# A change to a kernel

A Trainium2 kernel in raw Bass. Each change is traced through the code before it is run; then its result is given, and at the end why.

## The inputs

From the reference program:

~~~python
kernel_name = 'mk_conv_attn_hybrid_d4_conv_nchw128_r4_69c72a'
~~~

The reference program's inputs, by name, type and shape:

~~~text
x: float32 [4, 32, 16, 16]
L0_conv_wq: float32 [4, 32]
L0_conv_bq: float32 [4]
L0_conv_wk: float32 [4, 32]
L0_conv_bk: float32 [4]
L0_conv_wv: float32 [32, 32]
L0_conv_bv: float32 [32]
L0_conv_gamma: float32 [1]
L1_conv_gn_weight: float32 [32]
L1_conv_gn_bias: float32 [32]
L1_conv_w1: float32 [64, 32]
L1_conv_b1: float32 [64]
L1_conv_w2: float32 [32, 64]
L1_conv_b2: float32 [32]
L2_attn_Wq: float32 [32, 32]
L2_attn_Wk: float32 [32, 32]
L2_attn_Wv: float32 [32, 32]
L2_ffn_sigma: float32 [16]
L2_ffn_phi: float32 [1024, 16]
L2_ffn_M_u: float32 [4, 3, 32, 32]
L2_ffn_M_phi_plus: float32 [4, 16, 32, 32]
L2_ffn_M_phi_minus: float32 [4, 16, 32, 32]
L2_ffn_log_weights: float32 [4]
L2_ffn_gumbel: float32 [4]
L3_attn_mask: bool [4, 1024]
L3_attn_wq_w: float32 [512, 32]
L3_attn_wq_b: float32 [512]
L3_attn_wk_w: float32 [512, 32]
L3_attn_wk_b: float32 [512]
L3_attn_wv_w: float32 [512, 32]
L3_attn_wv_b: float32 [512]
L3_attn_dense_w: float32 [32, 512]
L3_attn_dense_b: float32 [32]
L3_ffn_router_w: float32 [32, 8]
L3_ffn_router_b: float32 [8]
L3_ffn_expert_w: float32 [8, 32, 32]
L3_ffn_expert_b: float32 [8, 32]
~~~

## The kernel

This version passes the check below. Parts that the changes do not touch are left out, as marked.

~~~python
from contextlib import ExitStack
import numpy as np
import concourse.bass as bass
from concourse import mybir
B, C, HW = 4, 32, 16
N = HW * HW
P = 128
NH = N // P
PAD = HW + 2
KN = 9
HEADS = 16
HG = HEADS // 4
KF = 16
NRES = 4
NE = 8
XA = 2 * C
KV = XA + 2
TAPS = 3
PH = 4
NA = N // PH
F32 = mybir.dt.float32
BF16 = mybir.dt.bfloat16
F16 = mybir.dt.float16
DQ = C // 8
ALU = mybir.AluOpType
ACT = mybir.ActivationFunctionType
AX = mybir.AxisListType.X
MAGIC = 12582912.0
MASKED = -1e30
TAP_SCALE = 1024.0
# ... lines 31 to 35 left out
TROWS = C // PH
TBLK = TROWS * N
LAGS = NA // 8
# ... lines 39 to 43 left out
def places(parts):
    at, out = 0, {}
    for name, width in parts.items():
        out[name] = (at, at + width)
        at += width
    return out, at
# ... lines 50 to 53 left out
WQ, WK, WE, WR, W3S = 0, 512, 1024, 1024 + NE * C, 1024 + NE * C + NE
def build(nc, x, w0, cols, c1, c2, c3, wqkv2, wmlp1, wmlp2, wmlp2t, mstu, phi, mu,
          wva, dwbd, kone, w3, c4, out):
    with ExitStack() as ctx:
        def sb(name, shape, dt=F32):
            return ctx.enter_context(nc.sbuf_tensor(name, shape, dt))
        sems = {}
        def s(name):
            if name not in sems:
                sems[name] = ctx.enter_context(nc.semaphore(name))
            return sems[name]
# ... lines 65 to 83 left out
        def part(tile, table, name):
            return tile[:, table[name][0]:table[name][1]]
        ident = part(c1_sb, P1, "ident")
# ... lines 87 to 94 left out
        seld = part(c4_sb, P4, "seld")
        sely = part(c4_sb, P4, "sely")
        selyc = part(c4_sb, P4, "selyc")
        eps = part(c4_sb, P4, "eps")
# ... lines 99 to 154 left out
        wl = sb("wl", [P, 40])
# ... lines 156 to 172 left out
        xa = sb("xa", [P, NH, B, XA])
        ee = pT[:, :, :, :].rearrange("p b h n -> p b (h n)")
        qf = big[:, 0:HG * B * N].rearrange("p (g b n) -> p g b n", g=HG, b=B)
        kf = big[:, HG * B * N:2 * HG * B * N].rearrange("p (b h n) -> p b h n", b=B, h=NH)
        w2h = sb("w2h", [P, HEADS, KV])
        kxt = sb("kxt", [P, B // 2, 512])
        kvd = sb("kvd", [P, B, HG, KV])
        ksb = sb("ksb", [P, B * HG, 32])
        dcs = prod[:, 0:4, :, :].rearrange("p b h n -> p b (h n)")
        ycs = prod[:, 4:6, :, :].rearrange("p b h n -> p b (h n)")
        den = sb("den", [P, NH, B * HEADS])
        r3 = sb("r3", [P, NH, B, 64], BF16)
        rT = sb("rT", [P, 2, N], BF16)
# ... lines 186 to 188 left out
        xst = sb("xst", [P, NH * B, 4, C], F16)
        xs = sb("xs", [P, NH, B, P], F16)
        whi = sb("whi", [P, W3S], F16)
        wst = sb("wst", [P, W3S], F16)
        lg = sb("lg", [P, NH * B, NE])
        lm = sb("lm", [P, NH * B])
# ... lines 195 to 197 left out
        x_out = sb("x_out", [P, N])
        ps = ctx.enter_context(nc.psum_tensor("ps", [P, 8, 512], F32))
        def bank(i, lo=0, hi=512):
            return ps[:, i, lo:hi]
        sc_bank = ps[:, 0:4, :].rearrange("p b (h n) -> p b h n", h=NH)
        turned_sums = bank(5, 0, N).rearrange("p (h n) -> p h n", h=NH)
        gpair_ps = bank(5, 256, 257)
        rank8_ps = bank(4, 256, 256 + NH * B * NE).rearrange("p (g e) -> p g e", e=NE)
        rank_ps = bank(4, 256, 328).rearrange("p (h n) -> p h n", h=NH)
        ptc = bank(7, 256, 512).rearrange("p (h n) -> p h n", h=NH)
        pt = ps[:, 0:4, :].rearrange("p b (k n) -> p (b k) n", k=4).rearrange("p (k h) n -> p k h n", h=NH)
        turned0 = (4, 0, 1, 2)
        turned = (4, 7, 0, 1)
        nbr = [(dy, dx) for dy in (-1, 0, 1) for dx in (-1, 0, 1)]
        around = ((1, 0), (0, 1), (1, 1), (1, -1))
        spread_order = (0, 1, 2, 3, 6, 4, 5, 7)
        pt_order = (0, 1, 2, 3, 6, 7, 4, 5)
        tap_banks = (5, 7, 2, 6)
        def tap_bank(n):
            return bank(tap_banks[n]).rearrange("p (a q x) -> p a q x", a=LAGS, q=PH)
        def tap_column(g):
            return tap_bank(g // 2)[:, :, :, LAGS * (g % 2):LAGS * (g % 2) + LAGS]
        def new_taps(k, n):
            return gtap[:, k, :, PH:2 * PH, 2 * n:2 * n + 2, :].rearrange("p a q g b -> p a q (g b)")
        def shifted(tile, dy, dx):
            return tile[:, 1 + dy:1 + dy + HW, 1 + dx:1 + dx + HW]
        def compact(dy, dx, h):
            return y3[:, 1 + dx, 1 + dy + 8 * h:9 + dy + 8 * h, :].rearrange("p r c -> p (r c)")
        def sums_of(n):
            return turned_sums[:, :, C:4 * C].rearrange("p h (q n) -> p h q n", q=3)[:, :, :, 3 * B * n:3 * B * n + 3 * B]
        def by_row(tile):
            return tile[:, :, :].rearrange("p h (q n) -> p h q n", q=3)
        def by_half(tile):
            return tile[:, :].rearrange("p (h r n) -> p h r n", h=NH, r=2)
        def flat(tile):
            return tile[:, :, :].rearrange("p h n -> p (h n)")
# ... lines 234 to 253 left out
        def stack_banks(nth):
            return (7, 6) if nth == 1 else (0, 1)
        def full(t):
            return t[tuple(slice(None) for _ in t.shape)]
        block = ctx.enter_context(nc.Block())
        @block.sync
        def _(sp):
            for name, group in loads:
                for dst, src in group:
                    sp.dma_start(full(dst), src).then_inc(s(name), 16)
            sp.wait_ge(s("taps_low"), 4)
            for part_rows, parts in ((range(1), (0, 1)), (range(1, PH), (0,)), (range(1, PH), (1,))):
# ... lines 266 to 277 left out
        def _(pool):
# ... lines 279 to 281 left out
            def step(ins):
                pool_count[0] += 1
                ins.then_inc(s("pool_step"), 1)
                pool.wait_ge(s("pool_step"), pool_count[0])
# ... lines 286 to 292 left out
            pool.wait_ge(s("in_b"), landed["in_b"])
            g.tensor_scalar(ident_neg[:, :], ident, -1.0, None, ALU.mult).then_inc(s("filled"), 1)
            pool.wait_ge(s("in_mu"), landed["in_mu"])
            pool.wait_ge(s("tap_weight"), 1)
# ... lines 297 to 304 left out
            g.memset(r3[:, :, :, :], 0.0).then_inc(s("filled"), 1)
            g.tensor_copy(ident_bf[:, :], ident).then_inc(s("filled"), 1)
            g.tensor_copy(ident_hf[:, :], ident).then_inc(s("filled"), 1)
            for h in range(NH):
                g.tensor_copy(xa[:, h, :, C - 1], col[:, COL_COS + h:COL_COS + h + 1].broadcast_to([P, B]))
                g.tensor_copy(xa[:, h, :, XA - 1], col[:, COL_SIN + h:COL_SIN + h + 1].broadcast_to([P, B])
                              ).then_inc(s("filled"), 1)
            g.tensor_scalar(ident_bn[:, :], ident, -1.0, None, ALU.mult).then_inc(s("filled"), 1)
            pool.wait_ge(s("in_c"), landed["in_c"])
            g.tensor_copy(rank9_bf[:, :], part(c2_sb, P2, "rank9")).then_inc(s("filled"), 1)
# ... lines 315 to 346 left out
        def _(act):
            a = nc.scalar
            step_count = [0]
            def step(ins):
                step_count[0] += 1
                ins.then_inc(s("act_step"), 1)
                act.wait_ge(s("act_step"), step_count[0])
            def ln_tail(nth, center_ps, var_ps):
                act.wait_ge(s("ln_center"), nth)
                a.activation(sq[:, :], center_ps, ACT.Square).then_inc(s("ln_sq"), 1)
                if nth == 1:
                    act.wait_ge(s("w2_ps"), 2)
                    a.activation(w2_sb[:, :], bank(7, 384, 384 + P), ACT.Copy, scale=float(C) ** -0.5).then_inc(s("w2"), 1)
                act.wait_ge(s("ln_var"), nth)
                act.wait_ge(s("eps_ready"), 1)
                step(a.activation(rstd[:, :], var_ps, ACT.Ln, bias=wl[:, 31:32]))
                a.activation(rstd[:, :], rstd[:, :], ACT.Exp, scale=-0.5).then_inc(s("ln_rstd"), 1)
            def token_rstd(nth, centred):
                a.activation(sq4[:, :, :], centred, ACT.Square).then_inc(s("sq4"), 1)
                act.wait_ge(s("var4"), nth)
                step(a.activation(rs4[:, :], rs4[:, :], ACT.Ln, scale=1.0 / C, bias=wl[:, 31:32]))
                a.activation(rs4[:, :], rs4[:, :], ACT.Exp, scale=-0.5).then_inc(s("rs4"), 1)
            def stack_high(nth):
                for h in range(NH):
# ... lines 371 to 379 left out
                a.activation(xs[:, 0, 0:nb, :].rearrange("p b n -> p (b n)"),
                             bank(stack_banks(nth)[0]).bitcast(F16)[:, 0:P * nb], ACT.Copy).then_inc(s("xs_a"), 1)
            def taps_high(n):
                act.wait_ge(s("tap_ps"), n + 1)
                a.activation(new_taps(0, n), tap_bank(n), ACT.Copy
                             ).then_inc(s("taps_high"), 1)
            def taps_low(n):
                act.wait_ge(s("tap_rest"), n + 1)
                a.activation(new_taps(1, n), tap_bank(n), ACT.Copy
                             ).then_inc(s("taps_low"), 1)
            def taps_late():
                early, now = gtap[:, 0, :, 0:PH, :, :], gtap[:, 0, :, PH:2 * PH, :, :]
                act.wait_ge(s("taps_high"), 4)
                a.activation(early[:, :, :, :, 1:LAGS], now[:, :, :, :, 0:LAGS - 1], ACT.Copy)
                a.activation(early[:, 1:LAGS, :, :, 0], now[:, 0:LAGS - 1, :, :, LAGS - 1], ACT.Copy).then_inc(s("high_late"), 1)
            for name, group in first_loads:
                for dst, src in group:
                    act.dma_start(full(dst), src).then_inc(s(name), 16)
            a.preload_act_table_set("natural_log_exp_and_others")
            act.wait_ge(s("in_cols"), landed["in_cols"])
            a.activation(wl[:, 16:17], col[:, COL_SIGMA:COL_SIGMA + 1], ACT.Ln).then_inc(s("sig"), 1)
            act.wait_ge(s("sig"), 1)
            a.activation(wl[:, 17:18], wl[:, 16:17], ACT.Exp, scale=0.25).then_inc(s("sig"), 1)
            act.wait_ge(s("lmax"), 1)
            a.activation(wl[:, 4:8], wl[:, 0:4], ACT.Exp, bias=wl[:, 8:9]).then_inc(s("lexp"), 1)
            act.wait_ge(s("qk0"), 2)
            a.activation(k0[:, :], bank(7, 0, N), ACT.Identity, bias=col[:, COL_BK:COL_BK + 1]).then_inc(s("k0"), 1)
            act.wait_ge(s("v_ps"), 1)
            a.activation(vtok[:, :, :, :].rearrange("p h b c -> p (h b c)"), bank(5, 0, N), ACT.Copy).then_inc(s("v"), 1)
            act.wait_ge(s("gbv"), 1)
            a.activation(xg[:, :], x_cl[:, :], ACT.Identity, bias=wl[:, 30:31]).then_inc(s("xg"), 1)
            act.wait_ge(s("phases"), 1)
            act.wait_ge(s("tap_weight"), 1)
            a.activation(phim[:, :], phi_sb[:, :], ACT.Copy, scale=wl[:, 14:15]).then_inc(s("phim"), 1)
            for b in range(B):
                act.wait_ge(s("nmax0"), b + 1)
                for h in range(NH):
                    ins = a.activation(pr[:, b, N * h:N * h + N], sc_bank[:, b, h, :], ACT.Exp,
                                       bias=nmax[:, h, b:b + 1], accum_out=psum[:, h, b:b + 1])
                ins.then_inc(s("p0"), 1)
            act.wait_ge(s("pT0_ps"), 4)
# ... lines 421 to 426 left out
            act.wait_ge(s("eps_ready"), 1)
            step(a.activation(rs[:, 0:1], st2[:, 1:2], ACT.Ln, bias=wl[:, 31:32]))
            a.activation(rs[:, 1:2], rs[:, 0:1], ACT.Exp, scale=-0.5).then_inc(s("gn_rstd"), 1)
            act.wait_ge(s("in_c"), landed["in_c"])
            act.wait_ge(s("gn_rstd"), 1)
# ... lines 432 to 447 left out
            step(a.activation(flat(nt), flat(n2), ACT.Ln, scale=float(2 ** 40)))
            a.activation(flat(rn), flat(nt), ACT.Exp, scale=-0.5, bias=wl[:, 29:30]).then_inc(s("rn0"), 1)
            act.wait_ge(s("cnt"), 2)
            a.activation(cnt_bf[:, :], cnt[:, :], ACT.Identity, bias=wl[0:B, 32:33]).then_inc(s("cnt_bf"), 1)
            taps_low(3)
            act.wait_ge(s("sim"), 1)
            act.wait_ge(s("gpair_ps"), 1)
            step(a.activation(gmu[:, 3:4], gpair_ps, ACT.Ln, bias=wl[:, 31:32]))
            a.activation(flat(wts), flat(sim), ACT.Exp).then_inc(s("simexp"), 1)
            step(a.activation(gmu[:, 4:5], gmu[:, 3:4], ACT.Exp, scale=-0.5))
            step(a.activation(gmu[:, 5:6], gmu[:, 4:5], ACT.Copy, scale=col[:, COL_GNW:COL_GNW + 1]))
            step(a.activation(gmu[:, 6:7], gmu[:, 5:6], ACT.Copy, scale=rs[:, 1:2]))
            a.activation(gy[:, :].rearrange("p (r c) -> p r c", c=HW), shifted(yp, 0, 0), ACT.Identity,
                         scale=gmu[:, 6:7], bias=col[:, COL_GNB:COL_GNB + 1]).then_inc(s("gy"), 1)
            taps_late()
            act.wait_ge(s("w2_ps"), 1)
            a.activation(cw2_sb[:, :, :].rearrange("p j n -> p (j n)"), bank(7, 0, 2 * P), ACT.Copy).then_inc(s("w2"), 1)
            act.wait_ge(s("hid_ps"), 1)
            act.wait_ge(s("in_e"), landed["in_e"])
            a.activation(hid[:, 0, :], bank(4, 0, N), ACT.Relu, bias=col[:, COL_B1:COL_B1 + 1]).then_inc(s("hid_a"), 1)
            ln_tail(1, bank(6, 0, N), bank(6, 256, 512))
            act.wait_ge(s("v_ps"), 2)
            a.activation(vtok[:, :, :, :].rearrange("p h b c -> p (h b c)"), bank(7, 0, N), ACT.Copy).then_inc(s("v"), 1)
            for b in range(B):
                act.wait_ge(s("nmax2"), b + 1)
                for h in range(NH):
                    ins = a.activation(pr[:, b, 128 * h:128 + 256 * h], bank(b, 128 * h, 128 + 256 * h), ACT.Exp,
                                       bias=nmax[:, h, b:b + 1], accum_out=psum[:, h, b:b + 1])
                ins.then_inc(s("p2"), 1)
            act.wait_ge(s("pT2_ps"), 4)
            a.activation(pT[:, 3, 1, 0:128], bank(2, 0, 128), ACT.Copy).then_inc(s("pT_b"), 1)
            act.wait_ge(s("rex_ps"), 2)
            a.activation(rgt[:, :], bank(5, 0, N), ACT.Copy).then_inc(s("rgt"), 1)
            ln_tail(2, bank(3, 0, N), bank(3, 256, 512))
            act.wait_ge(s("u4_ps"), 2)
            a.activation(u4[:, 0, :, :].rearrange("p b (h a) -> p h b a", h=2),
                         bank(7, 0, 256).rearrange("p (h b a) -> p h b a", h=2, b=B), ACT.Copy).then_inc(s("u4"), 1)
            act.wait_ge(s("w3"), 1)
            a.activation(whi[:, :], w3_sb[:, :], ACT.Copy, scale=col[:, COL_WS:COL_WS + 1]).then_inc(s("whi"), 1)
            act.wait_ge(s("tc_ps"), 1)
            token_rstd(1, bank(6, 0, N).rearrange("p (g c) -> p g c", c=C))
            stack_high(1)
            for t in range(16):
                act.wait_ge(s("qk3_ps"), t + 1)
                if t >= 4:
                    act.wait_ge(s("qk3"), t - 3)
                a.activation(ee[:, t % 4, :], bank(t % 4), ACT.Exp, bias=wl[:, 28:29]).then_inc(s("qk3_exp"), 1)
                if t in (7, 11):
                    p = (t - 7) // 4
                    act.wait_ge(s("kxt_ps"), p + 1)
                    a.activation(kxt[:, p, :], bank(4 + p), ACT.Copy).then_inc(s("kxt"), 1)
                if t in (13, 15):
                    p = (t - 13) // 2
                    act.wait_ge(s("kvd_ps"), p + 1)
                    for e in range(2):
                        a.activation(kvd[:, 2 * p + e, :, :], bank(6 - 2 * p + e, 0, HG * KV).rearrange("p (g n) -> p g n", g=HG),
                                     ACT.Copy).then_inc(s("kvd"), 1)
            for bp in range(2):
                act.wait_ge(s("rT_ps"), 2 * bp + 2)
                a.activation(rT[:, bp, :], bank(6 + bp, 0, 128).bitcast(BF16), ACT.Copy).then_inc(s("rT"), 1)
            act.wait_ge(s("rb_ps"), 3)
            a.activation(rbs[:, 0, :], bank(2), ACT.Copy).then_inc(s("rb_sb"), 1)
            act.wait_ge(s("rb_ps"), spread_order.index(6) + 1)
            a.activation(rbs[:, 1, :], bank(2), ACT.Copy).then_inc(s("rb_sb"), 1)
            act.wait_ge(s("tc_ps"), 2)
            token_rstd(2, bank(4, 0, N).rearrange("p (g c) -> p g c", c=C))
            stack_high(2)
            act.wait_ge(s("lx0"), 1)
            a.activation(lx[:, :, :], lx[:, :, :], ACT.Exp).then_inc(s("lexp"), 1)
            act.wait_ge(s("fin_ps"), 1)
            a.activation(by_half(x_out)[:, :, 0, :], bank(6, 0, 128).rearrange("p (h n) -> p h n", h=NH), ACT.Copy
                         ).then_inc(s("x_out"), 1)
        @block.vector
        def _(dve):
            v = nc.vector
            chain_count = [0]
            def small(ins):
                chain_count[0] += 1
                ins.then_inc(s("small"), 1)
                dve.wait_ge(s("small"), chain_count[0])
            def ln_apply(nth, k, out_ap):
                dve.wait_ge(s("ln_rstd"), nth)
                v.tensor_tensor(out_ap, bank(k, 0, N), rstd[:, :], ALU.mult).then_inc(s("ln_xln"), 1)
# ... lines 531 to 547 left out
            def stack_second(nth):
                dve.wait_ge(s("xs_ps"), 2 * nth)
                for h, b0, b1 in ((1, 0, 2), (0, 2, 4), (1, 2, 4)) if nth == 1 else ((1, 0, 4),):
                    if h == 0:
                        dve.wait_ge(s("xs_a"), 1)
                    v.tensor_copy(xs[:, h, b0:b1, :].rearrange("p b n -> p (b n)"),
                                  bank(stack_banks(nth)[h]).bitcast(F16)[:, P * b0:P * b1]).then_inc(s("xs_b"), 1)
            v.memset(wl[:, 31:32], 1e-5)
            v.memset(wl[:, 29:30], 20.0 * LN2)
# ... lines 557 to 564 left out
            small(v.tensor_reduce(wl[:, 9:10], wl[:, 4:8], AX, ALU.add))
            small(v.reciprocal(wl[:, 10:11], wl[:, 9:10]))
            soft, hard, mix = wl[:, 4:8], wl[:, 0:4], wl[:, 20:24]
            small(v.tensor_scalar(soft, soft, wl[:, 10:11], None, ALU.mult))
# ... lines 569 to 586 left out
            for b in range(B):
                if b == 3:
                    dve.wait_ge(s("p0"), B)
                    v.reciprocal(psum[:, :, :], psum[:, :, :]).then_inc(s("prob"), 1)
                dve.wait_ge(s("pT0_ps"), b + 1)
                cols_b = 2 * N if b < 3 else N
# ... lines 593 to 642 left out
            def compare(d):
                v.tensor_tensor(ge[:, d - 1, :, 0:(KN - d) * B], near[:, :, 0:(KN - d) * B], near[:, :, d * B:KN * B],
                                ALU.is_ge).then_inc(s("ge"), 1)
# ... lines 646 to 692 left out
            for b in range(B):
                if b == 3:
                    dve.wait_ge(s("p2"), B)
                    v.reciprocal(psum[:, :, :], psum[:, :, :]).then_inc(s("prob"), 1)
                dve.wait_ge(s("pT2_ps"), b + 1)
                cols_b = 384 if b < 3 else N
# ... lines 699 to 716 left out
            dve.wait_ge(s("whi"), 1)
            v.scalar_tensor_tensor(out=wst[:, :], in0=w3_sb[:, :], scalar=col[:, COL_WL:COL_WL + 1], in1=whi[:, :],
                                   op0=ALU.mult, op1=ALU.add).then_inc(s("wst"), 1)
            dve.wait_ge(s("w2h_ps"), 1)
            w2p = bank(1).rearrange("p (h e) -> p h e", h=HEADS)
            v.tensor_scalar(w2h[:, :, 0:C], w2p, col[:, COL_MCOS:COL_MCOS + 1], None, ALU.mult)
            v.tensor_scalar(w2h[:, :, C:2 * C], w2p, col[:, COL_MSIN:COL_MSIN + 1], None, ALU.mult)
            v.tensor_copy(w2h[:, :, XA:KV], kone_sb[:, None, :].broadcast_to([P, HEADS, 2])).then_inc(s("w2h"), 1)
            dve.wait_ge(s("segm"), 1)
            dve.wait_ge(s("y_ps"), 1)
# ... lines 727 to 732 left out
                        bank(1, 0, N).rearrange("p (h r e) -> p h r e", h=2, r=PH)).then_inc(s("ych"), 1)
            dve.wait_ge(s("ych"), 1)
            v.tensor_tensor(t3[:, :], t2[:, :], ych[:, :], ALU.add).then_inc(s("t3"), 1)
            normalise_stack(1, bank(6, 0, N).rearrange("p (g c) -> p g c", c=C))
            stack_second(1)
            dve.wait_ge(s("filled"), filled["ksb"])
            def key_sums(bp):
                v.tensor_tensor(ksb[:, 2 * HG * bp:2 * HG * bp + 2 * HG, 0:8].rearrange("p g (k t) -> p g k t", t=2),
                                kvd[:, 2 * bp:2 * bp + 2, :, XA:KV].rearrange("p b g t -> p (b g) t")[
                                    :, :, None, :].broadcast_to([P, 2 * HG, 4, 2]),
                                col[:, None, COL_KVM:COL_KVM + 4, None].broadcast_to([P, 2 * HG, 4, 2]), ALU.mult
                                ).then_inc(s("ksb"), 1)
            for t in range(16):
                dve.wait_ge(s("qk3_exp"), t + 1)
                if t < 8:
                    dst, z, e = kf[:, 2 * (t // 4) + t % 2, t // 2 % 2, :], bank(t % 4), ee[:, t % 4, :]
                else:
                    g0 = 2 * (t % 2)
                    dst = qf[:, g0:g0 + 2, (t - 8) // 2, :]
                    z = bank(t % 4).rearrange("p (g n) -> p g n", g=2)
                    e = ee[:, t % 4, :].rearrange("p (g n) -> p g n", g=2)
                v.scalar_tensor_tensor(out=dst, in0=e, scalar=1.0, in1=z, op0=ALU.min, op1=ALU.max
                                       ).then_inc(s("qk3"), 1)
                if t == 13:
                    dve.wait_ge(s("kvd"), 2)
                    key_sums(0)
            dve.wait_ge(s("kvd"), 4)
            key_sums(1)
            dve.wait_ge(s("in_g"), landed["in_g"])
            def den_by_place(bp):
                dve.wait_ge(s("den_ps"), bp + 1)
                v.tensor_tensor(dcs[:, 2 * bp:2 * bp + 2, :], bank(6 + bp).rearrange("p (b n) -> p b n", b=2),
                                csd[:, None, :].broadcast_to([P, 2, N]), ALU.mult).then_inc(s("dcs"), 1)
            def den_parts(bp):
                dve.wait_ge(s("dent_ps"), bp + 1)
                dv = den[:, :, 2 * HEADS * bp:2 * HEADS * bp + 2 * HEADS]
                db = dv.rearrange("p h (b k) -> p h b k", b=2)
                parts = [r3[:, :, 2 * bp:2 * bp + 2, HEADS * k:HEADS * k + HEADS] for k in range(3)]
                v.reciprocal(dv, bank(bp, 0, 4 * HEADS).rearrange("p (h k) -> p h k", h=NH)
                             ).then_inc(s("r3"), 1)
                dve.wait_ge(s("r3"), 2 * bp + 1)
                small(v.tensor_copy(parts[0], db))
                small(v.tensor_tensor(db, db, parts[0], ALU.subtract))
                small(v.tensor_copy(parts[1], db))
                v.tensor_tensor(parts[2], db, parts[1], ALU.subtract).then_inc(s("r3"), 1)
            def scale_queries(t):
                dve.wait_ge(s("rb_ps"), spread_order.index(t) + 1)
                b, gp = 2 * (t // 4) + t % 2, t // 2 % 2
                dst = qf[:, 2 * gp:2 * gp + 2, b, :]
                v.tensor_tensor(dst, dst, bank(t % 4).rearrange("p (g n) -> p g n", g=2), ALU.mult).then_inc(s("qs"), 1)
            dve.wait_ge(s("filled"), filled["r3"])
            for bp in range(2):
                den_by_place(bp)
            for bp in range(2):
# ... lines 787 to 797 left out
            def compare(d):
                v.tensor_tensor(ge4[:, d - 1, :, 0:NE - d], lg[:, :, 0:NE - d], lg[:, :, d:NE], ALU.is_ge
                                ).then_inc(s("ge4"), 1)
# ... lines 801 to 813 left out
            small(v.tensor_reduce(lm[:, :], lx[:, :, :], AX, ALU.add))
            small(v.reciprocal(lm[:, :], lm[:, :]))
            small(v.tensor_tensor(lx[:, :, :], lx[:, :, :], lm[:, :, None].broadcast_to([P, NH * B, NE]), ALU.mult))
            dve.wait_ge(s("exp_ps"), 1)
# ... lines 818 to 828 left out
        def _(pe):
            t = nc.tensor
            def keep_clock(n, free):
                for _ in range(n):
                    t.matmul(bank(free), ones_bf[:, 0:P], ones_bf[:, :], start=True, stop=True)
            def strip(tile, b, lo=0, hi=N, rows=32):
                return tile[32 * b:32 * b + rows, lo:hi]
            def ln_variance(nth, k):
                pe.wait_ge(s("ln_sq"), nth)
                t.matmul(bank(k, 256, 512), meanw, sq[:, :], start=True, stop=True, skip_group_check=True
                         ).then_inc(s("ln_var"), 1)
            def spread_sums(k):
                for h in range(NH):
                    for b in range(B):
                        mm = t.matmul(ps[32 * b:32 * b + 32, k, 128 * h:128 * h + 128],
                                      psum[:, h, b:b + 1].broadcast_to([P, C]), ident, start=(h == 0), stop=True,
                                      tile_position=(0, 32 * b), skip_group_check=True)
                mm.then_inc(s("rex_ps"), 1)
            def turn_stack(nth):
                for h in range(NH):
                    pe.wait_ge(s("x_low"), 2 * nth - 1 + h)
                    pe.wait_ge(s("x_high"), 2 * nth - 1 + h)
                    for b in range(B):
                        g = B * h + b
                        mm = t.transpose(bank(stack_banks(nth)[h]).bitcast(F16)[:, 128 * b:128 * b + 128],
                                         xst[:, g, :, :].rearrange("p k c -> p (k c)"), ident_hf[:, :])
                    mm.then_inc(s("xs_ps"), 1)
                pe.wait_ge(s("xs_a"), nth)
            def centre_tokens(src, last):
                for h in range(NH):
                    mm = t.matmul(bank(6, 128 * h, 128 * h + 128), src[:, 128 * h:128 * h + 128], center,
                                  start=(h == 0 and not last), stop=last, skip_group_check=True)
                if last:
                    mm.then_inc(s("tc_ps"), 1)
            pe.wait_ge(s("filled"), filled["ones_bf"])
            keep_clock(8, 0)
            pe.wait_ge(s("in_x"), landed["in_x"])
            pe.wait_ge(s("in_w0"), landed["in_w0"])
            for k in range(2):
                t.matmul(bank(4 + 3 * k, 0, N), w0_sb[:, k, :], x_cl[:, :], start=True, stop=True
                         ).then_inc(s("qk0"), 1)
            for h in range(NH):
                mm = t.matmul(bank(5, 128 * h, 128 * h + 128), x_cl[:, 128 * h:128 * h + 128], w0_sb[:, 2, :],
# ... lines 872 to 881 left out
            def tap_half(g):
                t.matmul(tap_column(g), mstu_sb[:, 128 * g:128 * g + 128],
                         phim[:, :].rearrange("p (q a b) -> p a q b", q=PH, a=LAGS), start=(g % 2 == 0), stop=False, skip_group_check=True)
            def tap_product(n):
                for g in (2 * n, 2 * n + 1):
                    tap_half(g)
            def tap_recent(n):
                t.matmul(tap_bank(n)[:, 0, 0:TAPS, 0::LAGS], ident,
                         mumix[:, 6 * n:6 * n + 6].rearrange("p (g l) -> p l g", g=2), start=False, stop=False,
                         skip_group_check=True).then_inc(s("tap_ps"), 1)
            def tap_rest(n):
                pe.wait_ge(s("taps_high"), n + 1)
                t.matmul(tap_bank(n), ident_neg[:, :], new_taps(0, n),
                         start=False, stop=True, skip_group_check=True).then_inc(s("tap_rest"), 1)
# ... lines 896 to 899 left out
            def turn0(b):
                pe.wait_ge(s("p0"), b + 1)
                for m in range(NH):
                    for h in range(NH):
                        k, lo = (3, 128 * h) if b == 3 and m == 1 else (turned0[b], 256 * m + 128 * h)
                        mm = t.transpose(bank(k, lo, lo + 128),
                                         pr[:, b, N * h + 128 * m:N * h + 128 * m + 128], ident)
                mm.then_inc(s("pT0_ps"), 1)
            def attend0(b, m):
                return t.matmul(ps[32 * b:32 * b + 32, 6, 0:N], vtok[:, m, b, :], pT[:, b, m, :],
                                start=(m == 0), stop=(m == 1), tile_position=(0, 32 * b), skip_group_check=True)
            tap_half(0)
            for b in range(3):
                tap_half(b + 1)
                if b == 0:
                    keep_clock(2, 6)
                turn0(b)
            pe.wait_ge(s("pT0"), 2)
# ... lines 918 to 941 left out
            def laplace(n):
                dy, dx = ((0, 0), (0, 1), (0, -1), (1, 0), (-1, 0))[n]
                rows, cols = slice(max(0, -dy), HW - max(0, dy)), slice(max(0, -dx), HW - max(0, dx))
                src = yp[:, 1 + rows.start + dy:1 + rows.stop + dy, 1 + cols.start + dx:1 + cols.stop + dx]
                dst = ps[0:C, 4, 0:N].rearrange("p (r c) -> p r c", c=HW)[:, rows, cols]
                mm = t.matmul(dst, lap_rs[:, 0:C] if n == 0 else lap_rs[:, C:2 * C], src, start=(n == 0), stop=(n == 4), tile_position=(0, 0),
                              skip_group_check=True)
                if n == 4:
                    mm.then_inc(s("lap_ps"), 1)
            def channel_sum(n, k, src):
                q, j = 1 + k // 3, 3 * n + k % 3
                return t.matmul(ps[C * q:C * q + C, 4, 0:N], slide_rs[:, C - B - B * j:2 * C - B - B * j], src,
                                start=(n == 0 and k % 3 == 0), stop=(n == 1), tile_position=(0, C * q),
                                skip_group_check=True)
# ... lines 956 to 966 left out
            def neighbour_dot(n, back):
                dy, dx = around[n]
                pe.wait_ge(s("prod"), n + 1)
                k = 3 * (dy + 1) + dx + 1
                if back:
                    return channel_sum(1, 8 - k, shifted(pd[:, n, :, :], -dy, -dx))
                return channel_sum(1, k, shifted(pd[:, n, :, :], 0, 0))
# ... lines 974 to 991 left out
            def neighbour(i):
                dy, dx = nbr[i + (i > 3)]
                for h in range(NH):
                    mm = t.transpose(pt[:, i, h, :], compact(dy, dx, h), ident)
                mm.then_inc(s("pt_ps"), 1)
# ... lines 997 to 1077 left out
            def turn2(b):
                pe.wait_ge(s("p2"), b + 1)
                if b == 1:
                    pe.wait_ge(s("v"), 2)
                for k in range(3):
                    o = bank(2, 0, 128) if b == 3 and k == 2 else bank(turned[b], 128 * k, 128 * k + 128)
                    mm = t.transpose(o, pr[:, b, 128 * k:128 * k + 128], ident)
                mm.then_inc(s("pT2_ps"), 1)
            def attend2(b, m):
                return t.matmul(ps[32 * b:32 * b + 32, 6, 128 * m:N], vtok[:, m, b, :],
                                pT[:, b, :, :].rearrange("p h n -> p (h n)")[:, 256 * m:256 + 128 * m],
                                start=(m == 0), stop=(m == 1), tile_position=(0, 32 * b), skip_group_check=True)
            keep_clock(5, 6)
            for b in range(B):
                turn2(b)
                if b < 3:
                    keep_clock(1, 6)
            pe.wait_ge(s("pT2"), 3)
            for b in range(3):
# ... lines 1097 to 1115 left out
            mm.then_inc(s("w2h_ps"), 1)
            keep_clock(6, 2)
            pe.wait_ge(s("xtr"), 1)
            for h in range(2):
                t.transpose(bank(7, 128 * h, 128 * h + 128), xtr[:, h, :, :].rearrange("p r d -> p (r d)"), ident
                            ).then_inc(s("u4_ps"), 1)
            pe.wait_ge(s("ftap"), 2 * 16 * PH * PH)
            yv = bank(0).rearrange("p (k b a) -> p k b a", k=2, b=B)
            early = 4
            def lag(k, j):
                return ftap_j[:, k, j // LAGS, j % LAGS, :]
            def taps_by_both(j):
                return t.matmul(yv[:, :, :, j:NA], lag(0, j), u4[:, :, :, 0:NA - j], start=False,
                                stop=(j == NA - 1), skip_group_check=True)
            def rest_by_high(j):
                return t.matmul(yv[:, 0, :, j:NA], lag(1, j), u4[:, 0, :, 0:NA - j], start=False, stop=False,
                                skip_group_check=True)
# ... lines 1133 to 1144 left out
            centre_tokens(t2, False)
            pe.wait_ge(s("w2h"), 1)
            by_channel = ident.rearrange("p (c q g) -> p q c g", c=PH, q=PH)
            for k in range(2):
                pe.wait_ge(s("ys"), k + 1)
                for h in range(2):
                    mm = t.matmul(bank(1, 128 * h, 128 * h + 128), ys[:, k, h, :, :].rearrange("p b a -> p (b a)"), by_channel,
                                  start=(k == 0 and h == 0), stop=(k == 1), skip_group_check=True)
                    if k == 1:
                        mm.then_inc(s("z_ps"), 1)
            keep_clock(4, 2)
            pe.wait_ge(s("ych"), 1)
            pe.wait_ge(s("filled"), filled["ident_hf"])
            centre_tokens(ych, True)
            keep_clock(8, 2)
            turn_stack(1)
            pe.wait_ge(s("wst"), 1)
            pe.wait_ge(s("filled"), filled["ones_bf"])
            def key_values(p, h):
                pe.wait_ge(s("qk3"), 4 * p + 2 * h + 2)
                if p == 0:
                    pe.wait_ge(s("xa"), h + 1)
                    pe.wait_ge(s("filled"), filled["xa"])
                for e in range(2):
                    mm = t.matmul(ps[XA * e:XA * e + XA, 4 + p, :], xa[:, h, 2 * p + e, :], kf[:, 2 * p + e, h, :],
                                  start=(h == 0), stop=(h == NH - 1), tile_position=(0, XA * e), skip_group_check=True)
                if h == 1:
                    mm.then_inc(s("kxt_ps"), 1)
            def fold_values(p):
                pe.wait_ge(s("kxt"), p + 1)
                for hd in range(HEADS):
                    q = 32 * (hd % 4)
                    for e in range(2):
                        mm = t.matmul(ps[q:q + 32, 6 - 2 * p + e, KV * (hd // 4):KV * (hd // 4) + KV],
                                      kxt[XA * e:XA * e + XA, p, 32 * hd:32 * hd + 32], w2h[XA * e:XA * e + XA, hd, :],
                                      start=True, stop=True, tile_position=(XA * e, q), skip_group_check=True)
                mm.then_inc(s("kvd_ps"), 1)
            def denominators(bp):
                pe.wait_ge(s("qk3"), 12 + 4 * bp)
                pe.wait_ge(s("ksb"), bp + 1)
                for b in (2 * bp, 2 * bp + 1):
                    for g in range(HG):
                        mm = t.matmul(ps[32 * g:32 * g + 32, 6 + bp, 256 * (b % 2):256 * (b % 2) + 256],
                                      ksb[:, HG * b + g, :], qf[:, g, b, :], start=True, stop=True,
                                      tile_position=(0, 32 * g))
                mm.then_inc(s("den_ps"), 1)
            pe.wait_ge(s("w2h"), 1)
            for n in range(16):
                if n >= 4:
                    pe.wait_ge(s("qk3"), n - 3)
                if n < 8:
                    b, h = 2 * (n // 4) + n % 2, n // 2 % 2
                    if n in (2, 4, 6):
                        pe.wait_ge(s("xs_b"), n // 2)
                    t.matmul(bank(n % 4), xs[:, h, b, :], wst[:, WK:WE], start=True, stop=True
                             ).then_inc(s("qk3_ps"), 1)
                else:
                    b, gp = (n - 8) // 2, n % 2
                    for g in (2 * gp, 2 * gp + 1):
                        o = bank(n % 4, 256 * (g % 2), 256 * (g % 2) + 256)
                        mm = t.matmul(o, wst[:, WQ + 128 * g:WQ + 128 * g + 128], xs[:, :, b, :], start=True, stop=True)
                    mm.then_inc(s("qk3_ps"), 1)
                if n in (5, 7, 9, 11):
                    key_values((n - 5) // 4, (n - 5) // 2 % 2)
                if n in (13, 15):
                    fold_values((n - 13) // 2)
            pe.wait_ge(s("in_g"), landed["in_g"])
            for bp in range(2):
                pe.wait_ge(s("qk3"), 13 + bp)
                t.matmul(bank(bp, 0, 4 * HEADS), ident, eps, start=True, stop=False, skip_group_check=True)
            for bp in range(2):
                denominators(bp)
            for bp in range(2):
                pe.wait_ge(s("dcs"), bp + 1)
                for h in range(NH):
                    for b in (2 * bp, 2 * bp + 1):
                        c0 = HEADS * (2 * h + b % 2)
                        mm = t.matmul(bank(bp, c0, c0 + HEADS), dcs[:, b, 128 * h:128 * h + 128], seld,
                                      start=False, stop=True, skip_group_check=True)
                mm.then_inc(s("dent_ps"), 1)
            pe.wait_ge(s("t3b"), 1)
            for h in range(NH):
                t.matmul(bank(4, 128 * h, 128 * h + 128), t3b[:, 128 * h:128 * h + 128], center,
                         start=(h == 0), stop=False, skip_group_check=True)
            keep_clock(2, 3)
            def spread(n):
                b, gp = 2 * (n // 4) + n % 2, n // 2 % 2
                if n == 6:
                    pe.wait_ge(s("rb_sb"), 1)
                elif n >= 4:
                    pe.wait_ge(s("qs"), (1, 2, 0, 3)[n - 4])
                q = 64 * (b % 2)
                for g in (2 * gp, 2 * gp + 1):
                    mm = t.matmul(bank(n % 4, 256 * (g % 2), 256 * (g % 2) + 256), selr_bf[q:q + 48, g, :],
                                  rT[q:q + 48, b // 2, :], start=True, stop=True)
                mm.then_inc(s("rb_ps"), 1)
            def attended(bp, gp):
                pe.wait_ge(s("qs"), 3 * bp + gp + 2)
                if gp:
                    pe.wait_ge(s("qs_pool"), bp + 1)
                for g in (2 * gp, 2 * gp + 1):
                    for b in (2 * bp, 2 * bp + 1):
                        q = 64 * (b % 2)
                        mm = t.matmul(ps[q:q + 64, 6 + bp, 0:N], kvd[:, b, g, 0:64], qf[:, g, b, :],
                                      start=(g == 0), stop=(g == HG - 1), tile_position=(0, q))
                if gp == 1:
                    mm.then_inc(s("y3_ps"), 1)
            pe.wait_ge(s("filled"), filled["selr_bf"])
            for bp in range(2):
                pe.wait_ge(s("r3"), 2 * bp + 2)
                for h in range(NH):
                    o = ps[:, 6 + bp, 64 * h:64 * h + 64].bitcast(BF16)
                    t.transpose(o, r3[:, h, 2 * bp:2 * bp + 2, :].rearrange("p b n -> p (b n)"), ident_bf[:, :]
                                ).then_inc(s("rT_ps"), 1)
                if bp == 0:
                    pe.wait_ge(s("rT"), 1)
                    for n in range(4):
                        if n == 1:
                            pe.wait_ge(s("r3"), 3)
                        spread(n)
            pe.wait_ge(s("rT"), 2)
            for n in spread_order[4:8]:
                spread(n)
                if n % 2:
                    attended(0, n // 2 % 2)
            for gp in range(2):
                attended(1, gp)
            for bp in range(2):
                pe.wait_ge(s("ycs"), bp + 1)
                for h in range(NH):
                    c0 = 128 * h + 64 * bp
                    mm = t.matmul(bank(4, c0, c0 + 64), ycs[:, bp, 128 * h:128 * h + 128], selyc, start=False, stop=True,
                                  skip_group_check=True)
            mm.then_inc(s("tc_ps"), 1)
            for r in range(2):
                t.matmul(bank(6 + r, 0, 128).rearrange("p (h n) -> p h n", h=NH), ident, by_half(t3b)[:, :, r, :], start=True,
                         stop=False, skip_group_check=True)
                for bp in range(2):
                    src = ycs[:, bp, :].rearrange("p (h r n) -> p h r n", h=NH, r=2)[:, :, r, :]
                    t.matmul(ps[64 * bp:64 * bp + 64, 6 + r, 0:128].rearrange("p (h n) -> p h n", h=NH), sely, src, start=False,
                             stop=False, tile_position=(0, 64 * bp), skip_group_check=True)
            keep_clock(3, 2)
            turn_stack(2)
            for h in range(NH):
                if h == 1:
                    pe.wait_ge(s("xs_b"), 4)
                for b in range(B):
                    g = B * h + b
                    mm = t.matmul(bank(5, NE * g, NE * g + NE), xs[:, h, b, :], wst[:, WR:W3S], start=True, stop=True)
            mm.then_inc(s("rout_ps"), 1)
            for h in range(NH):
                for b in range(B):
                    mm = t.matmul(sc_bank[:, b, h, :], xs[:, h, b, :], wst[:, WE:WR], start=True, stop=True)
            mm.then_inc(s("exp_ps"), 1)
            pe.wait_ge(s("ge4"), 1)
# ... lines 1300 to 1308 left out
            mm.then_inc(s("rank_ps"), 1)
            keep_clock(6, 5)
            for h in range(NH):
                for e in range(NE):
                    if e % 2 == 0:
                        pe.wait_ge(s("eprod"), NE // 2 * h + e // 2 + 1)
                    for r in range(2):
                        for q in range(2):
                            mm = t.matmul(ps[64 * q:64 * q + 64, 6 + r, 64 * h:64 * h + 64],
                                          eprod[64 * r:64 * r + 64, e, h, 64 * q:64 * q + 64],
                                          ident[64 * r:64 * r + 64, 64 * r:64 * r + 64], start=False, stop=(e == NE - 1),
                                          tile_position=(64 * r, 64 * q), skip_group_check=True)
            mm.then_inc(s("fin_ps"), 1)
def blocks(m):
    m = np.asarray(m)
    r, c = m.shape
    o = np.zeros((4 * r, 4 * c), m.dtype)
    for b in range(4):
        o[b * r:(b + 1) * r, b * c:(b + 1) * c] = m
    return o
def constants():
# ... lines 1330 to 1335 left out
    rank9 = np.tile(np.repeat(KN - 1 - np.arange(KN, dtype=f), B), NH)
# ... lines 1337 to 1340 left out
    rank8 = np.tile(NE - 1 - np.arange(NE, dtype=f), NH * B)
# ... lines 1342 to 1360 left out
    seld = ((strip < 8)[:, None] & (rows[:, None] // 32 * 4 + strip[:, None] // 2 == np.arange(HEADS))).astype(f)
# ... lines 1362 to 1381 left out
def kernel(**inputs):
# ... lines 1383 to 1390 left out
    def strips(v):
        return _np.tile(v, 4)[:, None]
    def qpad(v):
        return _np.concatenate([v, _np.zeros(C - v.shape[0], v.dtype)])
    def wpad(m):
        return _np.concatenate([m.T, _np.zeros((C, C - m.shape[0]), m.dtype)], 1)
    def row(v):
        return _np.broadcast_to(v.reshape(1, -1), (P, v.size))
    cols = _np.concatenate([
        strips(qpad(a["L0_conv_bq"])), strips(qpad(a["L0_conv_bk"])), row(a["L0_conv_gamma"]),
        strips(a["L0_conv_bv"]), strips(a["L1_conv_gn_weight"]), strips(a["L1_conv_gn_bias"]),
        _np.tile(a["L1_conv_b1"], 2)[:, None], strips(a["L1_conv_b2"]),
        _np.tile(a["L2_ffn_sigma"], 8)[:, None], kc["cos"], kc["sin"],
# ... lines 1404 to 1410 left out
    phi = _np.tile(a["L2_ffn_phi"][:N].reshape(NA, PH, KF).transpose(2, 1, 0).reshape(KF, N), (2 * NRES, 1))
# ... lines 1412 to 1430 left out
    for name, v in arrays.items():
        v = _np.ascontiguousarray(v)
        feeds["in_" + name] = v
        args[name] = nc.dram_tensor("in_" + name, v.shape, _mybir.dt.from_np(v.dtype), kind="ExternalInput").ap()
    o = nc.dram_tensor("out_0", (P, N), _mybir.dt.float32, kind="ExternalOutput").ap()
# ... lines 1436 to 1439 left out
~~~

## The check

Each version is built for the chip and then run in the instruction-level simulator with its race detector on. The run must end, and the outputs must be finite and agree with the reference within bounds. A version can fail by a data race, a semaphore race, a deadlock, NaN or inf, wrong values, a read of memory that it has not written, or a refusal by the build. The simulator fills memory that was never written with NaN and refuses most reads of bytes that still belong to an earlier tile.

## Change 1, to the kernel above

~~~diff
--- before.py
+++ after.py
@@ -210,7 +210,9 @@
         turned = (4, 7, 0, 1)
         nbr = [(dy, dx) for dy in (-1, 0, 1) for dx in (-1, 0, 1)]
         around = ((1, 0), (0, 1), (1, 1), (1, -1))
-        spread_order = (0, 1, 2, 3, 6, 4, 5, 7)
+        unit_bank = (0, 1, 2, 3, 6, 7, 0, 1, 2, 3, 0, 1, 2, 3, 0, 1)
+        unit_free = (0, 0, 0, 0, 0, 0, 1, 2, 3, 4, 7, 8, 9, 10, 11, 12)
+        spread_order = (0, 1, 2, 3, 4, 5, 6, 7)
         pt_order = (0, 1, 2, 3, 6, 7, 4, 5)
         tap_banks = (5, 7, 2, 6)
         def tap_bank(n):
@@ -491,13 +493,13 @@
                 act.wait_ge(s("qk3_ps"), t + 1)
                 if t >= 4:
                     act.wait_ge(s("qk3"), t - 3)
-                a.activation(ee[:, t % 4, :], bank(t % 4), ACT.Exp, bias=wl[:, 28:29]).then_inc(s("qk3_exp"), 1)
-                if t in (7, 11):
-                    p = (t - 7) // 4
+                a.activation(ee[:, t % 4, :], bank(unit_bank[t]), ACT.Exp, bias=wl[:, 28:29]).then_inc(s("qk3_exp"), 1)
+                if t in (8, 13):
+                    p = (t - 8) // 5
                     act.wait_ge(s("kxt_ps"), p + 1)
                     a.activation(kxt[:, p, :], bank(4 + p), ACT.Copy).then_inc(s("kxt"), 1)
-                if t in (13, 15):
-                    p = (t - 13) // 2
+                if t in (14, 15):
+                    p = t - 14
                     act.wait_ge(s("kvd_ps"), p + 1)
                     for e in range(2):
                         a.activation(kvd[:, 2 * p + e, :, :], bank(6 - 2 * p + e, 0, HG * KV).rearrange("p (g n) -> p g n", g=HG),
@@ -745,15 +747,15 @@
             for t in range(16):
                 dve.wait_ge(s("qk3_exp"), t + 1)
                 if t < 8:
-                    dst, z, e = kf[:, 2 * (t // 4) + t % 2, t // 2 % 2, :], bank(t % 4), ee[:, t % 4, :]
+                    dst, z, e = kf[:, 2 * (t // 4) + t % 2, t // 2 % 2, :], bank(unit_bank[t]), ee[:, t % 4, :]
                 else:
                     g0 = 2 * (t % 2)
                     dst = qf[:, g0:g0 + 2, (t - 8) // 2, :]
-                    z = bank(t % 4).rearrange("p (g n) -> p g n", g=2)
+                    z = bank(unit_bank[t]).rearrange("p (g n) -> p g n", g=2)
                     e = ee[:, t % 4, :].rearrange("p (g n) -> p g n", g=2)
                 v.scalar_tensor_tensor(out=dst, in0=e, scalar=1.0, in1=z, op0=ALU.min, op1=ALU.max
                                        ).then_inc(s("qk3"), 1)
-                if t == 13:
+                if t == 14:
                     dve.wait_ge(s("kvd"), 2)
                     key_sums(0)
             dve.wait_ge(s("kvd"), 4)
@@ -768,7 +770,7 @@
                 dv = den[:, :, 2 * HEADS * bp:2 * HEADS * bp + 2 * HEADS]
                 db = dv.rearrange("p h (b k) -> p h b k", b=2)
                 parts = [r3[:, :, 2 * bp:2 * bp + 2, HEADS * k:HEADS * k + HEADS] for k in range(3)]
-                v.reciprocal(dv, bank(bp, 0, 4 * HEADS).rearrange("p (h k) -> p h k", h=NH)
+                v.reciprocal(dv, bank(2 + bp, 0, 4 * HEADS).rearrange("p (h k) -> p h k", h=NH)
                              ).then_inc(s("r3"), 1)
                 dve.wait_ge(s("r3"), 2 * bp + 1)
                 small(v.tensor_copy(parts[0], db))
@@ -844,8 +846,8 @@
                                       psum[:, h, b:b + 1].broadcast_to([P, C]), ident, start=(h == 0), stop=True,
                                       tile_position=(0, 32 * b), skip_group_check=True)
                 mm.then_inc(s("rex_ps"), 1)
-            def turn_stack(nth):
-                for h in range(NH):
+            def turn_stack(nth, halves=range(NH)):
+                for h in halves:
                     pe.wait_ge(s("x_low"), 2 * nth - 1 + h)
                     pe.wait_ge(s("x_high"), 2 * nth - 1 + h)
                     for b in range(B):
@@ -853,7 +855,8 @@
                         mm = t.transpose(bank(stack_banks(nth)[h]).bitcast(F16)[:, 128 * b:128 * b + 128],
                                          xst[:, g, :, :].rearrange("p k c -> p (k c)"), ident_hf[:, :])
                     mm.then_inc(s("xs_ps"), 1)
-                pe.wait_ge(s("xs_a"), nth)
+                if 0 in halves:
+                    pe.wait_ge(s("xs_a"), nth)
             def centre_tokens(src, last):
                 for h in range(NH):
                     mm = t.matmul(bank(6, 128 * h, 128 * h + 128), src[:, 128 * h:128 * h + 128], center,
@@ -1157,7 +1160,7 @@
             pe.wait_ge(s("filled"), filled["ident_hf"])
             centre_tokens(ych, True)
             keep_clock(8, 2)
-            turn_stack(1)
+            turn_stack(1, (0,))
             pe.wait_ge(s("wst"), 1)
             pe.wait_ge(s("filled"), filled["ones_bf"])
             def key_values(p, h):
@@ -1190,28 +1193,33 @@
                 mm.then_inc(s("den_ps"), 1)
             pe.wait_ge(s("w2h"), 1)
             for n in range(16):
-                if n >= 4:
-                    pe.wait_ge(s("qk3"), n - 3)
+                if unit_free[n]:
+                    pe.wait_ge(s("qk3"), unit_free[n])
                 if n < 8:
                     b, h = 2 * (n // 4) + n % 2, n // 2 % 2
+                    if n == 2:
+                        turn_stack(1, (1,))
                     if n in (2, 4, 6):
                         pe.wait_ge(s("xs_b"), n // 2)
-                    t.matmul(bank(n % 4), xs[:, h, b, :], wst[:, WK:WE], start=True, stop=True
+                    if n == 4:
+                        pe.wait_ge(s("xs_b"), 3)
+                    t.matmul(bank(unit_bank[n]), xs[:, h, b, :], wst[:, WK:WE], start=True, stop=True
                              ).then_inc(s("qk3_ps"), 1)
                 else:
                     b, gp = (n - 8) // 2, n % 2
                     for g in (2 * gp, 2 * gp + 1):
-                        o = bank(n % 4, 256 * (g % 2), 256 * (g % 2) + 256)
+                        o = bank(unit_bank[n], 256 * (g % 2), 256 * (g % 2) + 256)
                         mm = t.matmul(o, wst[:, WQ + 128 * g:WQ + 128 * g + 128], xs[:, :, b, :], start=True, stop=True)
                     mm.then_inc(s("qk3_ps"), 1)
-                if n in (5, 7, 9, 11):
-                    key_values((n - 5) // 4, (n - 5) // 2 % 2)
-                if n in (13, 15):
-                    fold_values((n - 13) // 2)
+                if n in (7, 9, 11, 13):
+                    key_values((n - 7) // 4, (n - 7) // 2 % 2)
+                if n == 14:
+                    fold_values(0)
+            fold_values(1)
             pe.wait_ge(s("in_g"), landed["in_g"])
             for bp in range(2):
                 pe.wait_ge(s("qk3"), 13 + bp)
-                t.matmul(bank(bp, 0, 4 * HEADS), ident, eps, start=True, stop=False, skip_group_check=True)
+                t.matmul(bank(2 + bp, 0, 4 * HEADS), ident, eps, start=True, stop=False, skip_group_check=True)
             for bp in range(2):
                 denominators(bp)
             for bp in range(2):
@@ -1219,14 +1227,14 @@
                 for h in range(NH):
                     for b in (2 * bp, 2 * bp + 1):
                         c0 = HEADS * (2 * h + b % 2)
-                        mm = t.matmul(bank(bp, c0, c0 + HEADS), dcs[:, b, 128 * h:128 * h + 128], seld,
+                        mm = t.matmul(bank(2 + bp, c0, c0 + HEADS), dcs[:, b, 128 * h:128 * h + 128], seld,
                                       start=False, stop=True, skip_group_check=True)
                 mm.then_inc(s("dent_ps"), 1)
             pe.wait_ge(s("t3b"), 1)
             for h in range(NH):
                 t.matmul(bank(4, 128 * h, 128 * h + 128), t3b[:, 128 * h:128 * h + 128], center,
                          start=(h == 0), stop=False, skip_group_check=True)
-            keep_clock(2, 3)
+            keep_clock(2, 5)
             def spread(n):
                 b, gp = 2 * (n // 4) + n % 2, n // 2 % 2
                 if n == 6:
@@ -1259,7 +1267,7 @@
                 if bp == 0:
                     pe.wait_ge(s("rT"), 1)
                     for n in range(4):
-                        if n == 1:
+                        if n == 3:
                             pe.wait_ge(s("r3"), 3)
                         spread(n)
             pe.wait_ge(s("rT"), 2)
~~~

### Trace

1. Hunks in diff order.
   - Tables: `unit_bank` and `unit_free` are new, and `spread_order` becomes 0..7.
   - ACT loop: exp reads `bank(unit_bank[t])`. The kxt copies move to t = 8, 13 and the kvd copies to t = 14, 15.
   - DVE loop: `z` comes from `unit_bank`, and `key_sums(0)` moves to t = 14.
   - `den_parts`: the reciprocal reads bank 2+bp.
   - `turn_stack` gains `halves`, and its `xs_a` wait becomes conditional. Half 0 is called before the units and half 1 at n = 2.
   - PE loop: `unit_free` waits, an extra `xs_b` wait of 3 at n = 4, key_values at 7, 9, 11, 13, `fold_values(0)` at 14 and `fold_values(1)` after the loop.
   - The eps and dent matmuls go to bank 2+bp. `keep_clock(2, 3)` becomes bank 5.
   - The r3 wait moves from n = 1 to n = 3.

2. Is each unit's bank free when rewritten? DVE unit t raises qk3 to t+1 after the ACT exp of t (`qk3_exp`, t+1), so qk3 covers both readers.
   - n=6 (bank 0, after unit 0) needs 1, and the table gives 1. n=7 after unit 1 gives 2.
   - n=8 (bank 2, after unit 2) gives 3. n=9 (bank 3, after unit 3) gives 4.
   - n=10 (bank 0, after unit 6) gives 7. n=11 (bank 1, after unit 7) gives 8.
   - n=12 (after unit 8) gives 9, n=13 (after 9) gives 10, n=14 (after 10) gives 11, n=15 (after 11) gives 12.
   All ten match. Units 0 to 5 have entry 0 and depend on the earlier users of their banks.

3. Units 4 and 5 in banks 6 and 7: `stack_banks(1)` is (7, 6), so half 0 sits in bank 7 and half 1 in bank 6. ACT reads bank 7 once (`xs_a`). DVE `stack_second(1)` reads bank 6, then 7, then 6 again, giving xs_b 1, 2, 3. PE at n=4 waits xs_b 2 and then 3, and it waited `xs_a` in `turn_stack(1, (0,))`. Every reader is done before unit 4 writes bank 6, and unit 5 follows on the same queue. DVE's bank 7 read waits `xs_a`, so ACT and DVE do not meet there. This is ordered.

4. Does the split turn starve a reader?
   - Units 0 and 1 read `xs[:, 0, 0]` and `xs[:, 0, 1]`, which come from `xs_a`. That copy covers `0:nb`; nb is left out, but DVE fills b 2:4 of h=0 itself.
   - Unit 2 reads h=1, b=0. PE runs half 1 first and then waits xs_b 1. DVE waits xs_ps 2, reached by half 1 before that wait. There is no cycle on the printed lines.
   - Half 1 waits x_low 2 and x_high 2. ACT's loop over h sits before the `xs_a` copy, so x_high does not depend on half 1.
   - The ACT wait on xs_ps inside `stack_high` is left out. A wait of 2 there would block against the PE's `xs_a` wait. The copy reads only half 0's bank, so 2 is not needed, but the line is unseen.
   - Half 1 overwrites the centred tokens of bank 6 behind the same x_low and x_high waits as before. Units 0 and 1 between the halves touch only banks 0 and 1.

5. Banks 0 and 1 at units 0 and 1: PE waited `ych` 1, after DVE read the z data in bank 1. Bank 0's `yv` readers feed `ys`, on which PE waited to 2. `w2p` in bank 1 is read before `w2h`, also waited on. Both banks are free.

6. key_values data: at n=7, (p,h)=(0,0) waits qk3 2, units 0 and 1. At n=9, (0,1) waits 4. At n=11, (1,0) waits 6. At n=13, (1,1) waits 8. `kf` index 2*(t//4)+t%2, half t//2%2, agrees with each. The outputs stay in banks 4 and 5.

7. Deadlock around the moved copies?
   - ACT at t=8 waits kxt_ps 1. PE reaches it at n=9 with qk3 4, which needs only exps 0 to 3. Unit 8's qk3_ps 9 is issued at n=8 with qk3 3. It moves.
   - ACT at t=13 waits kxt_ps 2. PE needs qk3 10 at n=13 and 8 in key_values; exps up to t=13 are issued by then. It moves.
   - PE at n=14 waits qk3 11, issues unit 14 and then `fold_values(0)` with kxt 1. ACT at t=14 finds qk3_ps 15, then kvd_ps 1.
   - DVE after t=14 waits kvd 2, which ACT gives after its own t=14. PE at n=15 needs qk3 12, already passed. ACT's exp 15 needs qk3 12.
   - `fold_values(1)` needs kxt 2 from t=13, and ACT at t=15 then gets kvd_ps 2. kvd reaches 4. No cycle exists.

8. Fold banks: `6 - 2*p + e` is 6, 7 for p=0 and 4, 5 for p=1. At n=14 qk3 is at least 11, so units 4 and 5 are consumed. For p=1 the wait kxt 2 covers ACT's reads of banks 4 and 5. `denominators(0)` writes bank 6 after ksb 1, which follows kvd 2, and the reads of banks 6 and 7 are done by then. Its q data waits are qk3 12 and 16, matching units 8 to 11 and 12 to 15.

9. Denominator banks: the eps matmul to bank 2 waits qk3 13. The last unit there is 12. Bank 3 waits 14, and its last unit is 13. eps uses `start=True` over columns 0:64, and dent accumulates with `start=False` in those columns. Nothing else starts a group in banks 2 or 3 between; the clock matmuls moved to bank 5. As the Trainium skill says in "PSUM — Partial Sum Buffer", a first matmul clears the bank's bits, so staying in bank 3 would have wrecked the group; it does not stay. The DVE reciprocal reads bank 2+bp after dent_ps bp+1.

10. Does `keep_clock(2, 5)` overwrite live data? Bank 5 held fold results for p=1, b=3, read by ACT before kvd 4. PE waited ksb 2, which follows kvd 4. The next printed use is `rout_ps`, started afresh. No loss appears; DVE lines 787 to 797 are left out.

11. First spreads: n=0 and 1 write banks 0 and 1. Their last units, 14 and 15, were covered by qk3 16 in `denominators(1)`. n=2 writes bank 2, whose reciprocal ended before r3 2. n=3 writes bank 3 behind r3 3, exactly the reciprocal of bp=1. The moved wait fits, and `den_parts(1)` depends only on dent_ps 2, already issued.

12. New `spread_order`: PE runs 4, 5, attended(0,0), 6, 7, attended(0,1).
    - n=4 waits qs 1, n=5 waits qs 2, n=6 waits rb_sb 1, n=7 waits qs 3.
    - ACT reads bank 2 at rb_ps 3 and again at index(6)+1 = 7, the new place of spread 6. The DVE waits use the same index formula.
    - attended(0,0) needs qs 2 and carries `start` at g=0; attended(0,1) closes at g=3. The order is intact.
    - attended(0,1) needs qs_pool 1, fed from rb_sb 1. ACT gives it after rT 2, which PE already awaited.
    The scaling sequence on DVE and Pool is left out; the printed counts imply 0, 1, 3, 4, 5, 7, which is rising in the new order too.

13. Second turn: `turn_stack(2)` uses the default range, so `0 in halves` holds and `xs_a` 2 is awaited. Banks 0 and 1 were last read by scales 4 and 5, covered by qs 6. `keep_clock(3, 2)` follows attended(1,1), which waits qs_pool 2.

14. Weighing: no fault was found in bank reuse, counts or cycles. The riskiest new access is unit 4's write of bank 6, where the turned stack lay; `pe.wait_ge(s("xs_b"), 3)` closes it. The remaining doubt is the unseen ACT wait in `stack_high`, with deadlock as its form. The forecast is that the version passes.

Verdict before the run: it passes the check (chance of passing: 88 in 100).

### Result

The version passed the check.

## Why change 1 passed

A near version failed with a data race:

~~~text
PsumBankConflict: PSUM bank conflict (core 0): DVE READ(ps) and the earlier PE WRITE(ps) both use PSUM bank 3, partitions 0-31, and nothing orders them: the earlier instruction is PE instruction #576 and engine DVE is only synchronized with PE instructions through #572.
Prior Instruction I-1454 :  PE Matmult out=[dt.float32@ps_set+1536:[[4096, 128], [1, 512]]] in=[dt.bfloat16@ones_bf_set:[[512, 128], [1, 512]], dt.bfloat16@ones_bf_set:[[512, 128], [1, 128]]] start_tensor_calc=True stop_tensor_calc=True tile_size=(128, 128) tile_position=(0, 0) 
[cut]
~~~

From that version to this one:

~~~diff
--- before.py
+++ after.py
@@ -1235,5 +1235,5 @@
                 t.matmul(bank(4, 128 * h, 128 * h + 128), t3b[:, 128 * h:128 * h + 128], center,
                          start=(h == 0), stop=False, skip_group_check=True)
-            keep_clock(2, 3)
+            keep_clock(2, 5)
             def spread(n):
                 b, gp = 2 * (n // 4) + n % 2, n // 2 % 2
~~~

The change moves the second denominator group from bank 1 to bank 3: `t.matmul(bank(2 + bp, ...), ident, eps, ...)`, the `seld` matmuls, then DVE's `v.reciprocal(dv, bank(2 + bp, ...))`. DVE waits for `dent_ps` at bp+1, which covers PE only through the last `seld` matmul. PE then issues two centring matmuls and two clock matmuls, with no wait on the reciprocal. Only the bank argument keeps the clock matmuls away from it: `keep_clock(2, 5)`.

The near version differs in that line alone, `keep_clock(2, 3)`. Its message shows PE #576 writing bank 3 (offset 1536 = 3 × 512) from `ones_bf`, while DVE is synchronized only through #572. Counting two centring and two clock matmuls makes #576 the second clock matmul and #572 the last `seld` matmul. The DVE reader is likely the bp=1 reciprocal; the message does not name it.

The deciding rule is in the message and in the PSUM page: two engines on one bank and quadrant must be ordered. In the kernel before the change `keep_clock(2, 3)` was harmless beside these reads, because they used banks 0 and 1. Bank 5 is free: PE waited for `ksb` 2, which follows `kvd` 4, after ACT's fold copies. `spread(3)`, the next writer of bank 3, waits for `r3` 3, the bp=1 reciprocal.

On a chip. No chip run of this version is shown, and a pass in the simulator leaves that open.

The trace in hindsight. The forecast was right. Steps 9 and 10 decided it, but two statements are false.

Step 9, "staying in bank 3 would have wrecked the group": every `seld` matmul precedes `keep_clock` in PE order, so the group is complete. The harm is an unordered overwrite against the DVE read.

Step 7, "PE at n=15 needs qk3 12, already passed": PE's highest earlier wait was 11, at n=14. DVE reaches 12 from unit 11, which needs nothing later, so there is still no cycle.

Step 4's `xs_ps` wait in `stack_high` and step 12's scaling order rested on left-out lines; the run completed without deadlock or race, settling both in the simulator.

To carry over. When a PSUM result moves to another bank, check every filler matmul issued after the producer's last increment. It must not target a quadrant of the new bank that the reader uses unless the two are ordered, for example by PE first waiting for the reader.
